# A change to a kernel

A Trainium2 kernel in Tile. Each change is traced through the code before it is run; then its result is given, and at the end why.

## The inputs

The reference program's inputs, by name, type and shape:

~~~text
x: float32 [2708, 128]
adj: float32 [2708, 2708]
L0_gnn_W: float32 [128, 128]
L0_gnn_b: float32 [128]
L1_gnn_Wq: float32 [1024, 128]
L1_gnn_Wk: float32 [1024, 128]
L1_gnn_Wv: float32 [1024, 128]
L1_gnn_Wo: float32 [128, 1024]
L2_gnn_W_n: float32 [128, 128]
L2_gnn_b_n: float32 [128]
L2_gnn_W_c: float32 [128, 128]
L2_gnn_b_c: float32 [128]
L2_gnn_gamma: float32 [128]
L2_gnn_beta: float32 [128]
L3_gnn_weight: float32 [128, 128]
L3_gnn_bias: float32 [128]
L3_gnn_w1: float32 [128, 256]
L3_gnn_b1: float32 [128]
~~~

## The kernel

This version passes the check below. Parts that the changes do not touch are left out, as marked.

~~~python
from contextlib import ExitStack
import concourse.bass as bass
import concourse.tile as tile
from concourse import mybir
from concourse.masks import make_identity
from concourse._compat import with_exitstack
FP = mybir.dt.float32
AF = mybir.ActivationFunctionType
ALU = mybir.AluOpType
AX = mybir.AxisListType
PSUM = bass.MemoryType.PSUM
DRAM = bass.MemoryType.DRAM
P = 128
BK = 512
HEAD = 8
GRP = 4
SLOT = 32
KS = 16
ROOM = (16, 9, 8, 7, 7, 7, 6, 6, 6, 5, 5, 5, 5, 4, 4, 4, 4, 3, 3, 3, 2, 2)
I32 = mybir.dt.int32
U32 = mybir.dt.uint32
HF = mybir.dt.float16
Q_UP, K_UP, MOST = 2.0**13, 2.0**8, 2.0**15
MAX_ADJ = 37
MAX_LOGIT = 0.3
ALPHA = 0.3835537994
LOGIT = 1 / (ALPHA * Q_UP * K_UP)
POLY = (2.6071958561, 3.3987033779, 2.9538204677, 1.9332496968)
def _cuts(n, w):
    return [(s, min(w, n - s)) for s in range(0, n, w)]
# ... lines 31 to 53 left out
):
    nc = tc.nc
    N, C = x.shape
    assert C == P
    HD = wq.shape[0]
    assert HD == C * HEAD
    KC = HD // P
    NG = C // GRP
    rows = _cuts(N, P)
    NT = len(rows)
    NF = N // P
    REM = N - NF * P
    cols = _cuts(N, BK)
    NC = len(cols)
    assert NC <= 6
    assert NT == len(ROOM)
    EPS = 1e-5
    const = ctx.enter_context(tc.tile_pool(name="const", bufs=1))
    keep = ctx.enter_context(tc.tile_pool(name="keep", bufs=1))
    dram = ctx.enter_context(tc.tile_pool(name="dram", bufs=1, space=DRAM))
    ident = const.tile([P, P], FP, name="ident")
    make_identity(nc, ident)
    ident_h = const.tile([P, P], HF, name="ident_h")
    nc.vector.tensor_copy(ident_h, ident)
    ones = const.tile([P, P], FP, name="ones")
    nc.gpsimd.memset(ones, 1.0)
    eps = const.tile([P, 1], FP, name="eps")
    nc.gpsimd.memset(eps, EPS)
    x_sb = keep.tile([P, NT, C], FP, name="x_sb")
    deg = keep.tile([P, NT], FP, name="deg")
    nc.gpsimd.memset(deg, 1.0)
    adjT = dram.tile([N, N], FP, name="adjT")
    REC = 2 * KS + 1
    rec = keep.tile([P, NT, REC], I32, name="rec")
# ... lines 88 to 92 left out
    srt = keep.tile([P, NT, REC], I32, name="srt")
# ... lines 94 to 96 left out
    list_d = dram.tile([N, REC], I32, name="list_d")
    full = keep.tile([P, 1], FP, name="full")
    amin = keep.tile([P, NT], FP, name="amin")
    nc.gpsimd.memset(amin, 0.0)
    ovf = keep.tile([1, 1], I32, name="ovf")
    few = keep.tile([P, 1], FP, name="few")
    def neighbours(t, sz, a):
        nc.vector.tensor_reduce(amin[:sz, t : t + 1], a[:sz], axis=AX.X, op=ALU.min)
        yield
        for i in range(0, KS, 8):
            v = nval[:sz, t, i : i + 8]
            nc.vector.max(v, a[:sz])
            yield
            nc.vector.max_index(nbr[:sz, t, i : i + 8].bitcast(U32), v, a[:sz])
            yield
            if i + 8 < KS:
                nc.vector.match_replace(a[:sz], v, a[:sz], 0.0)
                yield
    def load_rows(eng, dst, src):
        if NF:
            eng.dma_start(dst[:, :NF], src[: NF * P].rearrange("(t p) c -> p t c", p=P))
        if REM:
            eng.dma_start(dst[:REM, NF], src[NF * P :])
    def store_rows(eng, dst, src):
        if NF:
            eng.dma_start(dst[: NF * P].rearrange("(t p) c -> p t c", p=P), src[:, :NF])
        if REM:
            eng.dma_start(dst[NF * P :], src[:REM, NF])
    load_rows(nc.sync, x_sb, x)
    def row_of(pool, src, name):
        r = pool.tile([1, src.shape[0]], FP, name=name)
        nc.sync.dma_start(r, src.rearrange("(o c) -> o c", o=1))
        return r
    def column_of(pool, src, name):
        r = pool.tile([src.shape[0], 1], FP, name=name)
        nc.sync.dma_start(r, src.rearrange("(c o) -> c o", o=1))
        return r
    def transposed(pool, work, ps, src, name):
        r, c = src.shape
        nr, ncc = r // P, c // P
        nat = work.tile([P, nr, c], FP, name=f"{name}_nat", tag="w_nat")
        nc.sync.dma_start(nat, src.rearrange("(t p) c -> p t c", p=P))
        dst = pool.tile([P, ncc, r], FP, name=name)
        for j in range(ncc):
            for i0, iw in _cuts(nr, 4):
                pt = ps.tile([P, BK], FP, name="w_ps", tag="tr")
# ... lines 143 to 146 left out
                nc.vector.tensor_copy(dst[:, j, i0 * P : (i0 + iw) * P], pt[:, : iw * P])
        return dst
    def norm_relu(pool, ps, name):
        h = pool.tile([P, NT, C], FP, name=f"h_{name}")
        hT = pool.tile([C, N], FP, name=f"hT_{name}")
        mv = pool.tile([P, NT, 2], FP, name=f"mv_{name}")
        nc.gpsimd.memset(mv, 1.0)
        for t, (_, sz) in enumerate(rows):
            st = pool.tile([P, nc.vector.BN_STATS_DIM], FP, name="ln_st", tag="ln_st", bufs=3)
            nc.vector.bn_stats(st[:sz], x_sb[:sz, t])
            nc.vector.bn_aggr(mv[:sz, t], st[:sz])
        rstd = pool.tile([P, NT], FP, name=f"rstd_{name}")
# ... lines 159 to 166 left out
        for t0, tw in _cuts(NT, 4):
            pt = ps.tile([P, BK], FP, name="ln_ps", tag="tr")
# ... lines 169 to 175 left out
            nc.vector.tensor_copy(hT[:, s0 : s0 + w], pt[:, :w])
        return h, hT
    with ExitStack() as ph:
        lp = ph.enter_context(tc.tile_pool(name="l0", bufs=1))
        ap = ph.enter_context(tc.tile_pool(name="l0_adj", bufs=3))
        tp = ph.enter_context(tc.tile_pool(name="l0_adjT", bufs=3))
        ps = ph.enter_context(tc.tile_pool(name="l0_ps", bufs=4, space=PSUM))
        pm = ph.enter_context(tc.tile_pool(name="l0_pm", bufs=2, space=PSUM))
        w0_sb = lp.tile([C, C], FP, name="w0_sb")
        nc.sync.dma_start(w0_sb, w0)
        b0_sb = row_of(lp, b0, "b0_sb")
        for t, (r0, sz) in enumerate(rows):
            a = ap.tile([P, N], FP, name="a_nat")
            nc.sync.dma_start(a[:sz], adj[r0 : r0 + sz])
            nc.vector.reduce_sum(deg[:sz, t : t + 1], a[:sz], axis=AX.X)
            at = tp.tile([P, NT, P], FP, name="a_tr")
            for m0, mw in _cuts(NT, 4):
                pt = ps.tile([P, 4, P], FP, name="a_ps", tag="tr")
# ... lines 194 to 197 left out
                if whole:
                    if (m0 // 4) % 2:
                        nc.vector.tensor_copy(at[:, m0 : m0 + whole, :sz], pt[:, :whole, :sz])
                    else:
                        nc.scalar.copy(at[:, m0 : m0 + whole, :sz], pt[:, :whole, :sz])
                if whole < mw:
                    nc.scalar.copy(at[:REM, NF, :sz], pt[:REM, whole, :sz])
            store_rows(nc.gpsimd, adjT[:, r0 : r0 + sz], at[:, :, :sz])
        h, hT = norm_relu(lp, ps, "0")
        dinv = lp.tile([P, NT], FP, name="dinv")
# ... lines 208 to 210 left out
        fc = lp.tile([P, NT, C], FP, name="fc")
        for t, (r0, sz) in enumerate(rows):
            pf = pm.tile([P, C], FP, name="fc_ps", tag="mm")
            nc.tensor.matmul(pf[:sz], hT[:, r0 : r0 + sz], w0_sb, start=True, stop=False)
            nc.tensor.matmul(pf[:sz], ones[0:1, :sz], b0_sb, start=False, stop=True)
            nc.vector.tensor_scalar_mul(fc[:sz, t], pf[:sz], dinv[:sz, t : t + 1])
        for t, (r0, sz) in enumerate(rows):
            at = tp.tile([P, NT, P], FP, name="a_tr")
            load_rows(nc.sync, at[:, :, :sz], adjT[:, r0 : r0 + sz])
            po = pm.tile([P, C], FP, name="l0_o", tag="mm")
            for m, (_, mz) in enumerate(rows):
                nc.tensor.matmul(
                    po[:sz], at[:mz, m, :sz], fc[:mz, m], start=m == 0, stop=m == NT - 1
                )
            nc.vector.scalar_tensor_tensor(
                x_sb[:sz, t], po[:sz], dinv[:sz, t : t + 1], x_sb[:sz, t], ALU.mult, ALU.add
            )
    VW = HEAD + 1
    QKV = 3 * HEAD + 1
    q_at, k_at, v_at = (slice(i * HEAD, (i + 1) * HEAD) for i in range(3))
    qkv_c = dram.tile([P, N + 1, QKV], FP, name="qkv_c")
    o_c = dram.tile([P, N, HEAD], FP, name="o_c")
    KW = NF * P + P
    q_n = dram.tile([N, C, HEAD], FP, name="q_n")
    kv_n = dram.tile([N, C, 2 * HEAD], FP, name="kv_n")
    more_n = dram.tile([N, C, VW], FP, name="more_n")
    o_g = dram.tile([NG, P, GRP * NT * VW], FP, name="o_g")
    def runs(d, t0, n=P):
        sh, r = d * N % P, d * N // P + t0
        if sh + n <= P:
            return [(0, n, sh, r)]
        return [(0, P - sh, sh, r), (P - sh, n, 0, r + 1)]
    def from_heads(eng, dst, src, d, t0, nt, n=P):
        for p0, p1, c, r in runs(d, t0, n):
            eng.dma_start(dst[p0:p1], src[c : c + p1 - p0, r : r + nt])
    def to_heads(eng, dst, src, d, t0, nt, n=P):
        for p0, p1, c, r in runs(d, t0, n):
            eng.dma_start(dst[c : c + p1 - p0, r : r + nt], src[p0:p1])
    top = keep.tile([P, 4], FP, name="top")
    most2 = keep.tile([P, 2, C], FP, name="most2")
    x1_d = dram.tile([N, C], FP, name="x1_d")
    store_rows(nc.sync, x1_d, x_sb)
    with ExitStack() as ph:
        lp = ph.enter_context(tc.tile_pool(name="l1p", bufs=1))
        wk_pool = ph.enter_context(tc.tile_pool(name="l1w", bufs=2))
        op = ph.enter_context(tc.tile_pool(name="l1o", bufs=2))
        ps = ph.enter_context(tc.tile_pool(name="l1p_ps", bufs=2, space=PSUM))
        pm = ph.enter_context(tc.tile_pool(name="l1p_pm", bufs=6, space=PSUM))
        def by_head(src, name):
            nat = wk_pool.tile([P, KC, C], FP, name=f"{name}_nat", tag="w_nat")
            nc.sync.dma_start(nat, src.rearrange("(t p) c -> p t c", p=P))
            dst = lp.tile([P, HEAD, C], FP, name=name)
            for i0, iw in _cuts(KC, 4):
                pt = ps.tile([P, BK], FP, name="w_ps", tag="tr")
# ... lines 265 to 270 left out
                )
            return dst
        wT = [
            by_head(w, f"wT{i}")
# ... lines 275 to 277 left out
        zero = lp.tile([P, QKV], FP, name="zero")
        nc.gpsimd.memset(zero, 0.0)
        nc.sync.dma_start(qkv_c[:, N], zero)
        for c0, cw in cols:
            ot = op.tile([P, BK, QKV], FP, name="qkv")
            nc.gpsimd.memset(ot[:, :, 3 * HEAD :], 1.0)
            for i in range(3):
                for e in range(HEAD):
                    pq = pm.tile([P, BK], FP, name="qkv_ps", tag="mm")
                    nc.tensor.matmul(
                        pq[:, :cw], wT[i][:, e], hT[:, c0 : c0 + cw], start=True, stop=True
                    )
                    scale = (ALPHA * C**-0.5 * Q_UP, K_UP, 1.0)[i]
# ... lines 291 to 296 left out
    def load_wo(lp, wk_pool, ps, tag):
        wo_nat = wk_pool.tile([P, HD], FP, name="wo_nat", tag=tag)
        nc.sync.dma_start(wo_nat, wo)
        wo_h = wo_nat.rearrange("p (c k) -> p k c", k=HEAD)
        woT = lp.tile([P, HEAD, C], FP, name="woT")
        for k0, kw in _cuts(HEAD, 4):
            pt = ps.tile([P, 4, C], FP, name="wo_ps", tag="tr")
            for k in range(kw):
                nc.tensor.transpose(pt[:, k], wo_h[:, k0 + k], ident)
            nc.vector.tensor_copy(woT[:, k0 : k0 + kw], pt[:, :kw])
        return woT
    def project_out(op, ps, woT, t):
        r0, sz = rows[t]
        o = op.tile([P, P, HEAD], FP, name="o_cr", tag="tmp")
# ... lines 311 to 314 left out
        po = ps.tile([P, C], FP, name="l1_o", tag="tr")
# ... lines 316 to 321 left out
    NB = -(-N // BK)
    BW = -(-N // NB // 2) * 2
    blocks = [min(b * BW, N - BW) for b in range(NB)]
    assert N % 2 == 0
    CH = 3
    with ExitStack() as ph:
        lp = ph.enter_context(tc.tile_pool(name="l1_c", bufs=1))
        knp = ph.enter_context(tc.tile_pool(name="l1_kn", bufs=1))
        kp = ph.enter_context(tc.tile_pool(name="l1_k", bufs=2))
        lg = ph.enter_context(tc.tile_pool(name="l1_lg", bufs=4))
        big = ph.enter_context(tc.tile_pool(name="l1_big", bufs=3))
        tm = ph.enter_context(tc.tile_pool(name="l1_tm", bufs=2))
        sm = ph.enter_context(tc.tile_pool(name="l1_sm", bufs=2))
        ps_l = ph.enter_context(tc.tile_pool(name="l1_psl", bufs=2, space=PSUM))
        ps_o = ph.enter_context(tc.tile_pool(name="l1_pso", bufs=1, space=PSUM))
        ps_t = ph.enter_context(tc.tile_pool(name="l1_pst", bufs=1, space=PSUM))
        LAG = 6
        cw = lp.tile([P, NT, KS], FP, name="c_w")
        HT = 12
        def split(raw, his, los):
            four = knp.tile([P, HT, GRP, 4, HEAD], HF, name="four", tag="four")[:, : raw.shape[2]]
            f = [four[:, :, :, e].rearrange("p t i k -> p i t k") for e in range(4)]
            for e in his:
                nc.vector.tensor_copy(f[e], raw)
            for e in los:
                nc.gpsimd.tensor_tensor(f[e], raw, f[his[0]], ALU.subtract)
            return four
        def prepare(g, got):
            raw = kp.tile([P, GRP, NT, QKV], FP, name="raw")
            rest = kp.tile([P, GRP, SLOT], FP, name="v_rest")
            nc.gpsimd.memset(rest, 0.0)
            for i in range(GRP):
                d = g * GRP + i
                from_heads(nc.sync, raw[:, i], qkv_c, d, 0, NT)
            if REM:
                for i in range(GRP):
                    for p0, p1, c, r in runs(g * GRP + i, NF, REM):
                        o = SLOT * i
                        nc.sync.dma_start(
                            rest[o + p0 : o + p1, i : i + 1, :VW],
                            qkv_c[c : c + p1 - p0, r : r + 1, 2 * HEAD :],
                        )
            yield
            yield
            kT = kp.tile([P, KW], HF, name="kT")
            qT = kp.tile([P, N], HF, name="qT")
            got.append((kT, qT, raw, rest))
            for e, at in enumerate((q_at, k_at)):
                sq = knp.tile([P, GRP, NT, HEAD], FP, name="sq", tag="four")
                nc.gpsimd.tensor_tensor(sq, raw[:, :, :, at], raw[:, :, :, at], ALU.mult)
                n2 = sm.tile([P, GRP, NT], FP, name="n2")
                yield
                nc.vector.reduce_sum(n2, sq, axis=AX.X)
                nc.vector.tensor_reduce(
                    most2[:, e, g * GRP : (g + 1) * GRP], n2, axis=AX.X, op=ALU.max
                )
                yield
            nc.gpsimd.memset(kT[:, NF * P :], 0.0)
            for at, his, los, dst in ((k_at, (0, 1), (2, 3), kT), (q_at, (0, 2), (1, 3), qT)):
                for m0, mw in _cuts(NT, 4):
                    if m0 % HT == 0:
                        four = split(raw[:, :, m0 : min(NT, m0 + HT), at], his, los)
                        yield
                        yield
                    pt = ps_t.tile([P, BK], HF, name="f_ps", tag="tr")
                    for m in range(mw):
                        mz = rows[m0 + m][1]
                        nc.tensor.transpose(
                            pt[:, m * P : m * P + mz],
                            four[:mz, m0 % HT + m].rearrange("p i e k -> p (i e k)"),
                            ident_h[:mz, :mz],
                        )
                    w = min(NF - m0, mw) * P
                    if dst is qT:
                        w = min(N - m0 * P, mw * P)
                    nc.vector.tensor_copy(dst[:, m0 * P : m0 * P + w], pt[:, :w])
                    if dst is kT and w < mw * P:
                        for i in range(GRP):
                            b = slice(SLOT * i, SLOT * (i + 1))
                            o = NF * P + SLOT * i
                            nc.vector.tensor_copy(kT[b, o : o + REM], pt[b, w : w + REM])
                    yield
        def sums(g, oT):
            ro = lp.tile([P, NT, GRP, VW], FP, name="o_raw")
            for m0, mw in _cuts(NT, 4):
                pt = ps_t.tile([P, 4, GRP, SLOT], FP, name="o_ps", tag="tr")
                for m in range(mw):
# ... lines 409 to 411 left out
                    )
                w = min(NF - m0, mw)
                nc.vector.tensor_copy(ro[:, m0 : m0 + w], pt[:, :w, :, :VW])
                if w < mw:
                    nc.vector.tensor_copy(ro[:REM, NF], pt[:REM, w, :, :VW])
                yield
            flat = ro.rearrange("p t i k -> p (t i k)")
            w = NF * GRP * VW
            nc.sync.dma_start(o_g[g, :, :w], flat[:, :w])
            if REM:
                nc.sync.dma_start(o_g[g, :REM, w:], flat[:REM, w:])
            yield
        def by_node(g):
            raw = big.tile([P, GRP, NT, QKV], FP, name="n_raw", tag="big")
# ... lines 426 to 428 left out
            kv = lp.tile([P, NT, GRP, 2, HEAD], FP, name="n_kv", tag="n_kv")
            qn = lp.tile([P, NT, GRP, HEAD], FP, name="n_q")
# ... lines 431 to 448 left out
        def search(t):
            r0, sz = rows[t]
            a = big.tile([P, N], FP, name="an", tag="big")
            nc.sync.dma_start(a[:sz], adj[r0 : r0 + sz])
            yield "loaded"
            yield from neighbours(t, sz, a)
        def ahead(gens):
            gens = list(gens)
            next(gens[0])
            yield
            for a, b in zip(gens, gens[1:] + [None]):
                for n, _ in enumerate(a):
                    yield
                    if n == 0 and b is not None:
                        next(b)
                        yield
        def in_order():
            B = KS + 1
            cnt = sm.tile([P, NT], FP, name="s_cnt")
            on = lp.tile([P, NT, KS], FP, name="s_on", tag="r_on")
            nc.vector.tensor_scalar(on, nval, 0.0, None, ALU.is_gt)
            nc.vector.reduce_sum(cnt, on, axis=AX.X)
            ki = tm.tile([P, B, NT], I32, name="s_ki", tag="tmp")
            nc.gpsimd.iota(ki, pattern=[[-1, B], [0, NT]], base=KS, channel_multiplier=0)
            ui = tm.tile([P, P], I32, name="s_ui", tag="c_q")
            nc.gpsimd.iota(ui, pattern=[[1, P]], base=0, channel_multiplier=-1)
            yield
            up = tm.tile([P, P], FP, name="s_up", tag="c_q")
            nc.vector.tensor_copy(up, ui)
            nc.vector.tensor_scalar(up, up, 0.0, None, ALU.is_gt)
            is_in = tm.tile([P, B, NT], FP, name="s_in", tag="tmp")
# ... lines 480 to 485 left out
            W = B * NT
            pt = ps_t.tile([P, BK], FP, name="s_tot", tag="tr")
            nc.tensor.matmul(pt[:, :W], ones, flat_in, start=True, stop=True)
            acc = [big.tile([P, W], FP, name=f"s_acc{i}", tag="big") for i in range(2)]
            nc.vector.memset(acc[0][:, :1], 0.0)
            nc.vector.tensor_copy(acc[0][:, 1:], pt[:, : W - 1])
            pt = ps_t.tile([P, BK], FP, name="s_pre", tag="tr")
            nc.tensor.matmul(pt[:, :W], up, flat_in, start=True, stop=True)
            pre = big.tile([P, W], FP, name="s_before", tag="big")
            nc.vector.tensor_copy(pre, pt[:, :W])
            yield
            a, b = acc
            w = 1
            while w < W:
                nc.vector.tensor_copy(b[:, :w], a[:, :w])
                nc.vector.tensor_tensor(b[:, w:], a[:, w:], a[:, : W - w], ALU.add)
# ... lines 502 to 506 left out
            place = sm.tile([P, NT], FP, name="s_place")
# ... lines 508 to 510 left out
            at = sm.tile([P, NT], I32, name="s_at")
            nc.vector.tensor_copy(at, place)
            yield
            for t, (_, sz) in enumerate(rows):
                nc.gpsimd.indirect_dma_start(
                    out=list_d,
                    out_offset=bass.IndirectOffsetOnAxis(ap=at[:sz, t : t + 1], axis=0),
                    in_=rec[:sz, t],
                    in_offset=None,
# ... lines 520 to 525 left out
            over = lp.tile([P, NT, KS], FP, name="s_over", tag="r_on")
# ... lines 527 to 535 left out
        S = 2
        def from_neighbours():
# ... lines 538 to 540 left out
            nc.vector.tensor_scalar_add(cw, cw, -1.0)
            todo = [(t, s0, w) for t in range(NT) for s0, w in _cuts(ROOM[t], S)]
            qs, kvs, cs, accs = {}, {}, {}, {}
            done = []
            def load(b):
                t, s0, w = todo[b]
                r0, sz = rows[t]
                if s0 == 0:
                    qs[t] = tm.tile([P, C, HEAD], FP, name="c_q", tag="c_q")
# ... lines 550 to 555 left out
                kvs[b] = big.tile([P, S, C, 2, HEAD], FP, name="c_kv", tag="big")
# ... lines 557 to 565 left out
            def logits(b):
                t, s0, w = todo[b]
                sz = rows[t][1]
                cs[b] = sm.tile([P, S, C], FP, name="c_c")
                for e in range(w):
                    z = tm.tile([P, C, HEAD], FP, name="c_z", tag="tmp")
                    nc.vector.tensor_tensor(
                        z[:sz], kvs[b][:sz, e, :, 0], qs[t][:sz], ALU.mult
                    )
                    yield
                    nc.vector.reduce_sum(cs[b][:sz, e], z[:sz], axis=AX.X)
                    yield
            def values(b):
                t, s0, w = todo[b]
                r0, sz = rows[t]
                c, kv = cs.pop(b), kvs.pop(b)
                if s0 == 0:
                    accs[t] = lp.tile([P, C, VW], FP, name="c_acc", tag="n_kv")
# ... lines 584 to 590 left out
                for e in range(w):
                    first = s0 + e == 0
                    z = acc[:, :, :HEAD]
                    if not first:
                        z = tm.tile([P, C, HEAD], FP, name="c_z", tag="tmp")
# ... lines 596 to 612 left out
                if s0 + w == ROOM[t]:
                    done.append(t)
            def store():
                while done:
                    t = done.pop()
                    sz = rows[t][1]
                    nc.gpsimd.indirect_dma_start(
                        out=more_n.rearrange("n c k -> n (c k)"),
                        out_offset=bass.IndirectOffsetOnAxis(ap=s_row[:sz, t], axis=0),
                        in_=accs.pop(t)[:sz].rearrange("p c k -> p (c k)"),
                        in_offset=None,
                    )
            load(0)
            yield
            for b in range(len(todo) + 1):
                if b + 1 < len(todo):
                    load(b + 1)
                    yield
                if b < len(todo):
                    yield from logits(b)
                store()
                if b:
                    yield from values(b - 1)
                if b < len(todo):
                    t, _, w = todo[b]
                    sz = rows[t][1]
                    nc.scalar.activation(cs[b][:sz, :w], cs[b][:sz, :w], AF.Exp, scale=LOGIT)
# ... lines 640 to 642 left out
        def normalise(g):
            w = GRP * VW
            ro = tm.tile([P, NT, GRP, VW], FP, name="r_raw", tag="tmp")
            co = tm.tile([P, NT, GRP, VW], FP, name="r_more", tag="c_q")
            flat = ro.rearrange("p t i k -> p (t i k)")
            nc.sync.dma_start(flat[:, : NF * w], o_g[g, :, : NF * w])
            if REM:
                nc.sync.dma_start(flat[:REM, NF * w :], o_g[g, :REM, NF * w :])
            hs = slice(g * GRP, (g + 1) * GRP)
            load_rows(
# ... lines 653 to 659 left out
            rs = sm.tile([P, NT, GRP], FP, name="r_rs")
            on = lp.tile([P, GRP, NT, HEAD], FP, name="r_on")
            for t0, nt, sz in ((0, NF, P), (NF, 1, REM)):
                if not (nt and sz):
                    continue
                ts = slice(t0, t0 + nt)
# ... lines 666 to 677 left out
        def by_turns(a, b):
            gens = [a, b]
            while gens:
                for gen in list(gens):
                    try:
                        next(gen)
                        yield
                    except StopIteration:
                        gens.remove(gen)
        first = by_turns(
            ahead(search(t) for t in range(NT)), ahead(by_node(g) for g in range(NG))
# ... lines 689 to 691 left out
        for t, (r0, sz) in enumerate(rows):
            need = min((((r0 + sz) * P - 1) // N) // GRP, NG - 1)
            while done <= need:
                beside.append((normalise(done), done))
                done += 1
            beside.append((project_out(tm, ps_t, woT, t), need))
        def step(gens, summed):
            while gens and gens[0][1] < summed:
                try:
                    next(gens[0][0])
                    return True
                except StopIteration:
                    gens.pop(0)
        def run(gen):
            for _ in gen:
                pass
        last_t = NF if REM else NF - 1
        waiting = []
        def times_values(at_least):
            while len(waiting) > at_least:
                g, b, t, _, _ = waiting[0]
                n = GRP if t < NF else 1
                if len(waiting) < n + at_least:
                    return
                if t == 0:
                    accs.append(ps_o.tile([P, BK], FP, name="acc"))
                acc = accs[-1]
                _, _, raw, rest = got[g]
                flat = raw.rearrange("p i t k -> p (i t k)")
                for _ in range(n):
                    _, _, _, i, p = waiting.pop(0)
                    for j in [i] if t < NF else range(GRP):
                        o = (j * NT + t) * QKV + 2 * HEAD
                        nc.tensor.matmul(
                            acc[SLOT * j : SLOT * (j + 1), :BW],
                            flat[:, o : o + SLOT] if t < NF else rest[:, j],
                            p,
                            start=t == 0,
                            stop=t == last_t,
                        )
                if t == last_t:
                    if b == 0:
                        oTs.append(kp.tile([P, N], FP, name="oT", bufs=1))
                    nc.vector.tensor_copy(
                        oTs[g][:, blocks[b] : blocks[b] + BW], acc[:, :BW]
                    )
                    if b == NB - 1:
                        soon.insert(0, (sums(g, oTs[g]), -1))
        def logits_of(g, b, t, i, out):
            kT, qT = got[g][:2]
            r = slice(SLOT * i, SLOT * (i + 1)) if t < NF else slice(0, P)
            nc.tensor.matmul(
                out,
                kT[r, t * P : (t + 1) * P],
                qT[r, blocks[b] : blocks[b] + BW],
                start=True,
                stop=True,
            )
        class Polynomial:
            def __init__(self, g, b, t):
                self.at = g, b, t
                self.todo = set(range(GRP))
                xt = big.tile([P, 2, GRP, BW], FP, name="xt", tag="big")
                self.x, self.p = xt[:, 0], xt[:, 1]
                self.steps = self.evaluate()
            def take(self, busy):
                free = self.todo - busy
                if not free:
                    return
                i = max(free)
                self.todo.remove(i)
                pt = ps_t.tile([P, BK], FP, name="x_ps", tag="tr")
                logits_of(*self.at, i, pt[:, :BW])
                nc.vector.tensor_scalar_mul(self.x[:, i], pt[:, :BW], 1 / (Q_UP * K_UP))
            def evaluate(self):
                x, p = (a.rearrange("p i n -> p (i n)") for a in (self.x, self.p))
                t = x
                for c in POLY[::-1]:
                    nc.vector.scalar_tensor_tensor(p, t, c, x, ALU.add, ALU.mult)
                    t = p
                    yield
                nc.gpsimd.tensor_scalar_add(p, p, 1.0)
                yield
            def step(self):
                return not self.todo and next(self.steps, "done") == "done"
            def finish(self):
                while self.todo:
                    self.take(set())
                while not self.step():
                    pass
        got, oTs, accs = [], [], []
        soon = []
        AWAY = (3, 9)
        away = {}
        plan = []
        def stream():
            for g in range(NG):
                for b in range(NB):
                    mine = away.pop((g, b), {})
                    plan[:] = [e for e in plan if e[:2] != (g, b)]
                    for t in range(NF):
                        if t in mine:
                            yield g, b, t, None, mine[t]
                            continue
                        for i in range(GRP):
                            yield g, b, t, i, None
                    if REM:
                        yield g, b, NF, 0, None
        with tc.manual_schedule():
            run(prepare(0, got))
            src = stream()
            live = None
            n = 0
            more = True
            while more:
                chunk = []
                while len(chunk) < CH:
                    it = next(src, None)
                    if it is None:
                        more = False
                        break
                    g, b, t, i, poly = it
                    if (b, t, i) == (0, 0, 0):
                        while len(got) <= g or (soon and g):
                            if not step(soon, 0):
                                break
                        if g + 1 < NG:
                            soon.append((prepare(g + 1, got), -1))
                    if (t, i) == (0, 0) and beside[0][1] >= 0:
                        nxt = (g, b + 1) if b + 1 < NB else (g + 1, 0)
                        if nxt[0] < NG:
                            away[nxt] = {}
                            plan += [(*nxt, a) for a in AWAY]
                    if i is None:
                        poly.finish()
                        if poly is live:
                            live = None
                        chunk.append((g, b, t, None, poly))
                        if sum(e[3] is not None for e in chunk) == 0:
                            waiting += [(g, b, t, e, poly.p[:, e]) for e in range(GRP)]
                            chunk.pop()
                        continue
                    chunk.append((g, b, t, i, None))
                    if sum(e[3] is not None for e in chunk) == CH:
                        break
                if not chunk:
                    break
                mine = [e for e in chunk if e[3] is not None]
                k = len(mine)
                s = ps_l.tile([P, CH, BK], FP, name="sT")
                p = lg.tile([P, CH, BW], FP, name="p")
                for e, (g, b, t, i, _) in enumerate(mine):
                    logits_of(g, b, t, i, s[:, e, :BW])
                if live is None and plan:
                    g, b, t = plan[0]
                    if len(got) > g:
                        plan.pop(0)
                        live = Polynomial(g, b, t)
                        away[g, b][t] = live
                busy = {e[3] for e in mine} if all(e[2] < NF for e in mine) else set(range(GRP))
                if live is not None and live.todo:
                    live.take(busy)
                elif live is not None and n % 4 and live.step():
                    live = None
                nc.scalar.activation(p[:, :k], s[:, :k, :BW], AF.Exp, scale=LOGIT)
                e = 0
                for g, b, t, i, poly in chunk:
                    if i is None:
                        waiting += [(g, b, t, j, poly.p[:, j]) for j in range(GRP)]
                    else:
                        waiting.append((g, b, t, i, p[:, e]))
                        e += 1
                times_values(LAG)
                g = mine[0][0]
                n += 1
                if n % 4 == 0:
                    if not step(soon, 0) and first is None:
                        step(beside, max(g - 1, 0))
                elif n % 4 == 2 and soon and len(soon) > 1:
                    step(soon, 0)
                elif first is not None:
                    if n % 4 == 2:
                        continue
                    try:
                        next(first)
                    except StopIteration:
                        first = None
                elif n % 4 != 2:
                    step(beside, max(g - 1, 0))
            times_values(0)
            while step(soon, 0):
                pass
            while step(beside, NG):
                pass
    with ExitStack() as ph:
        gp = ph.enter_context(tc.tile_pool(name="l1g", bufs=1))
        gw = ph.enter_context(tc.tile_pool(name="l1g_w", bufs=2))
        g_l = ph.enter_context(tc.tile_pool(name="l1g_l", bufs=1, space=PSUM))
        g_t = ph.enter_context(tc.tile_pool(name="l1g_t", bufs=1, space=PSUM))
        g_o = ph.enter_context(tc.tile_pool(name="l1g_o", bufs=1, space=PSUM))
        q_f = dram.tile([N, P, HEAD], FP, name="q_f")
        k_f = dram.tile([N, P, HEAD], FP, name="k_f")
        v_f = dram.tile([N, P, VW], FP, name="v_f")
        o_f = dram.tile([N, P, HEAD], FP, name="o_f")
        nc.vector.memset(top, 0.0)
        p2 = gp.tile([C, 2], FP, name="p2")
        for e in range(2):
            pt = g_t.tile([P, BK], FP, name="g_tr", tag="tr")
# ... lines 900 to 907 left out
        pt = g_t.tile([P, BK], FP, name="g_tr", tag="tr")
        nc.tensor.transpose(pt[:4, :P], top, ident)
        t4 = gp.tile([4, 1], FP, name="top4")
        nc.vector.tensor_reduce(t4, pt[:4, :P], axis=AX.X, op=ALU.max)
        pt = g_t.tile([P, BK], FP, name="g_tr", tag="tr")
        nc.tensor.transpose(pt[:1, :4], t4, ident[:4, :4])
        bnd = gp.tile([1, 6], FP, name="bound")
# ... lines 915 to 924 left out
        pt = g_t.tile([P, BK], FP, name="g_tr", tag="tr")
        nc.tensor.matmul(pt[:, :1], ones[0:1], bnd[:, 5:6], start=True, stop=True)
        nc.vector.tensor_copy(few, pt[:, :1])
        nc.vector.tensor_tensor(bnd[:, 4:5], bnd[:, 4:5], bnd[:, 5:6], ALU.mult)
        flag = gp.tile([1, 2], I32, name="flag")
# ... lines 930 to 935 left out
        with tc.For_i(0, once):
            for r0, sz in rows:
                for at, dst in ((0, q_f), (HEAD, k_f), (2 * HEAD, v_f)):
                    b = gw.tile([P, P, dst.shape[2]], FP, name="bounce", tag="b")
                    nc.sync.dma_start(
                        b[:, :sz], qkv_c[:, r0 : r0 + sz, at : at + dst.shape[2]]
                    )
                    nc.sync.dma_start(dst[r0 : r0 + sz].rearrange("r c h -> c r h"), b[:, :sz])
        def flat(src):
            return src.rearrange("r c h -> (r c) h")
        with tc.For_i(0, heads) as d:
            nat = []
            for src in (q_f, k_f, v_f):
                a = gp.tile([P, NT, src.shape[2]], FP, name=f"g_nat{len(nat)}")
                f = flat(src)[bass.ds(d * N, N)]
                load_rows(nc.sync, a, f)
                nat.append(a)
            q, k, v = nat
            kT = gp.tile([HEAD, N], FP, name="g_kT")
            for t, (r0, sz) in enumerate(rows):
                pt = g_t.tile([P, BK], FP, name="g_tr", tag="tr")
                nc.tensor.transpose(pt[:HEAD, :sz], k[:sz, t], ident[:sz, :sz])
                nc.vector.tensor_copy(kT[:, r0 : r0 + sz], pt[:HEAD, :sz])
            o = gp.tile([P, NT, HEAD], FP, name="g_o")
            for t, (r0, sz) in enumerate(rows):
                an = gw.tile([P, N], FP, name="g_adj")
                nc.sync.dma_start(an[:sz], adj[r0 : r0 + sz])
                pt = g_t.tile([P, BK], FP, name="g_tr", tag="tr")
                nc.tensor.transpose(pt[:HEAD, :sz], q[:sz, t], ident[:sz, :sz])
                qT = gw.tile([HEAD, P], FP, name="g_qT")
                nc.vector.tensor_copy(qT[:, :sz], pt[:HEAD, :sz])
                pl = g_l.tile([P, NC, BK], FP, name="g_l")
                for c, (c0, cw) in enumerate(cols):
                    nc.tensor.matmul(
                        pl[:sz, c, :cw], qT[:, :sz], kT[:, c0 : c0 + cw], start=True, stop=True
                    )
                    nc.vector.scalar_tensor_tensor(
# ... lines 973 to 979 left out
                mx = gw.tile([P, 1], FP, name="g_mx")
# ... lines 981 to 983 left out
                po = g_o.tile([P, VW], FP, name="g_acc")
                for m, (m0, mz) in enumerate(rows):
                    pt = g_t.tile([P, BK], FP, name="g_tr", tag="tr")
# ... lines 987 to 989 left out
                    pT = gw.tile([P, P], FP, name="g_pT")
# ... lines 991 to 994 left out
                rs = gw.tile([P, 1], FP, name="g_rs")
# ... lines 996 to 998 left out
        with tc.For_i(0, once):
            for r0, sz in rows:
                b = gw.tile([P, P, HEAD], FP, name="bounce", tag="b")
# ... lines 1002 to 1008 left out
    with ExitStack() as ph:
        lp = ph.enter_context(tc.tile_pool(name="l2", bufs=1))
        wk_pool = ph.enter_context(tc.tile_pool(name="l2w", bufs=2))
        ap = ph.enter_context(tc.tile_pool(name="l2_adj", bufs=4))
        ps = ph.enter_context(tc.tile_pool(name="l2_ps", bufs=2, space=PSUM))
# ... lines 1014 to 1021 left out
        di = lp.tile([P, NT], FP, name="di")
# ... lines 1023 to 1025 left out
        diB = lp.tile([P, N], FP, name="diB")
        for t, (r0, sz) in enumerate(rows):
            dg = lp.tile([P, P], FP, name="dg", tag="dg", bufs=2)
            nc.vector.tensor_scalar_mul(dg[:sz, :sz], ident[:sz, :sz], di[:sz, t : t + 1])
            pd = ps.tile([P, BK], FP, name="d_ps", tag="tr")
            nc.tensor.matmul(pd[:, :sz], ones[:sz], dg[:sz, :sz], start=True, stop=True)
            nc.scalar.copy(diB[:, r0 : r0 + sz], pd[:, :sz])
        ag = lp.tile([C, N], FP, name="ag")
        with tc.tile_pool(name="l2_pa", bufs=1, space=PSUM) as pa:
            pg = pa.tile([C, NC, BK], FP, name="pg")
            for t, (r0, sz) in enumerate(rows):
                a = ap.tile([P, N], FP, name="a2")
# ... lines 1038 to 1047 left out
        y = lp.tile([C, N], FP, name="y2")
        st = lp.tile([C, NC, nc.vector.BN_STATS_DIM], FP, name="bn_st")
        for c, (c0, cw) in enumerate(cols):
            py = ps.tile([P, BK], FP, name="y_ps", tag="tr")
            nc.tensor.matmul(
                py[:, :cw], wnT[:, 0], ag[:, c0 : c0 + cw], start=True, stop=False
            )
            nc.tensor.matmul(
                py[:, :cw], wcT[:, 0], hT[:, c0 : c0 + cw], start=False, stop=True
            )
            nc.scalar.activation(y[:, c0 : c0 + cw], py[:, :cw], AF.Identity, bias=bias)
            nc.vector.bn_stats(st[:, c], y[:, c0 : c0 + cw])
        mv = lp.tile([C, 2], FP, name="bn_mv")
        nc.vector.bn_aggr(mv, st.rearrange("p c k -> p (c k)"))
        rstd = lp.tile([C, 1], FP, name="bn_rstd")
        nc.scalar.activation(rstd, mv[:, 1:2], AF.Sqrt, bias=eps)
        nc.vector.reciprocal(rstd, rstd)
        for c, (c0, cw) in enumerate(cols):
# ... lines 1066 to 1068 left out
            for t, (r0, sz) in enumerate(rows):
                if c0 <= r0 < c0 + cw:
                    pt = ps.tile([P, BK], FP, name="y_tr", tag="tr")
                    nc.tensor.transpose(pt[:sz, :C], y[:, r0 : r0 + sz], ident)
                    nc.vector.tensor_tensor(x_sb[:sz, t], x_sb[:sz, t], pt[:sz, :C], ALU.add)
    gate_d = dram.tile([N + 1, 2 * C], FP, name="gate_d")
    own_d = dram.tile([N, 2 * C], FP, name="own_d")
    with ExitStack() as ph:
        lp = ph.enter_context(tc.tile_pool(name="l3", bufs=1))
        w3_sb = lp.tile([C, C], FP, name="w3_sb")
# ... lines 1079 to 1081 left out
        bn = lp.tile([P, NT, C], FP, name="bn")
        more = lp.tile([P, NT, C], FP, name="more")
        nc.gpsimd.memset(more, 0.0)
        with tc.tile_pool(name="l3w", bufs=1) as wk_pool, tc.tile_pool(
            name="l3_pw", bufs=4, space=PSUM
        ) as ps, tc.tile_pool(name="l3_tab", bufs=4) as tp:
            w1T = transposed(lp, wk_pool, ps, w1, "w1T")
            h, hT = norm_relu(lp, ps, "3")
            for t, (r0, sz) in enumerate(rows):
                pw = ps.tile([P, BK], FP, name="ab_ps", tag="tr")
# ... lines 1092 to 1101 left out
                g = tp.tile([P, 2, C], FP, name="tab")
# ... lines 1103 to 1106 left out
            z = tp.tile([1, 2 * C], FP, name="tab_z")
            nc.vector.memset(z, 0.0)
            nc.sync.dma_start(gate_d[N : N + 1], z)
        def gated(pool, own, sz, idx, val, k):
            g = pool.tile([P, KS, 2 * C], FP, name="g")[:, :k]
# ... lines 1112 to 1118 left out
            z = pool.tile([P, KS, C], FP, name="z")[:, :k]
# ... lines 1120 to 1123 left out
            c = pool.tile([P, KS], FP, name="c")[:, :k]
# ... lines 1125 to 1131 left out
        with tc.tile_pool(name="l3_more", bufs=2) as mp, tc.tile_pool(
            name="l3_once", bufs=1
        ) as m1, tc.tile_pool(name="l3_mps", bufs=1, space=PSUM) as ps:
            revj = m1.tile([P, N], FP, name="revj")
            last = m1.tile([P, NT], FP, name="last")
            count = m1.tile([P, NT], FP, name="count")
# ... lines 1138 to 1140 left out
            with tc.For_i(0, nc.values_load(ovf, min_val=0, max_val=1)):
                ri = mp.tile([P, N], I32, name="key")
                nc.gpsimd.iota(ri, pattern=[[-1, N]], base=N, channel_multiplier=0)
                nc.vector.tensor_copy(revj, ri)
                for t, (r0, sz) in enumerate(rows):
                    key = mp.tile([P, N], FP, name="key")
# ... lines 1147 to 1149 left out
            most = mp.tile([P, 1], FP, name="most")
            nc.vector.tensor_reduce(most, count, axis=AX.X, op=ALU.max)
            pt = ps.tile([P, BK], FP, name="most_ps", tag="most_ps")
            nc.tensor.transpose(pt[:1, :P], most, ident)
            n_f = mp.tile([1, 1], FP, name="n_f")
            nc.vector.tensor_reduce(n_f, pt[:1, :P], axis=AX.X, op=ALU.max)
            nc.vector.tensor_scalar_add(n_f, n_f, 7.0)
            n_i = mp.tile([1, 1], I32, name="n_i")
# ... lines 1158 to 1160 left out
            with tc.For_i(0, rounds):
                for t, (r0, sz) in enumerate(rows):
                    key = mp.tile([P, N], FP, name="key")
# ... lines 1164 to 1170 left out
                    m = mp.tile([P, 8], FP, name="key_m")
                    nc.vector.max(m[:sz], key[:sz])
                    nc.vector.tensor_copy(last[:sz, t : t + 1], m[:sz, 7:8])
                    f = mp.tile([P, 8], FP, name="col_f")
                    idx = mp.tile([P, 8], I32, name="idx")
                    ent = mp.tile([P, 8], I32, name="ent")
                    val = mp.tile([P, 8], FP, name="val")
                    nc.vector.tensor_scalar(f[:sz], m[:sz], -1.0, float(N), ALU.mult, ALU.add)
                    nc.vector.tensor_copy(idx[:sz], f[:sz])
                    row = mp.tile([P, 1], I32, name="row_i")
                    nc.gpsimd.iota(row, pattern=[[0, 1]], base=r0, channel_multiplier=1)
                    base = mp.tile([P, 1], FP, name="row_f")
# ... lines 1183 to 1198 left out
                    e = mp.tile([P, C], FP, name="extra")
# ... lines 1200 to 1203 left out
            with tc.For_i(0, nc.values_load(ovf, min_val=0, max_val=1)):
                for t, (r0, sz) in enumerate(rows):
                    pt = ps.tile([P, BK], FP, name="more_ps", tag="most_ps")
                    nc.tensor.transpose(pt[:, :sz], more[:sz, t], ident[:sz, :sz])
                    mT = mp.tile([C, P], FP, name="more_T")
                    nc.vector.tensor_copy(mT[:, :sz], pt[:, :sz])
                    pt = ps.tile([P, BK], FP, name="more_ps", tag="most_ps")
# ... lines 1211 to 1214 left out
        gp = ph.enter_context(tc.tile_pool(name="l3_g", bufs=4))
        ready = []
        def scatter():
            t, ot = ready.pop(0)
            sz = rows[t][1]
            nc.gpsimd.indirect_dma_start(
                out=out,
                out_offset=bass.IndirectOffsetOnAxis(ap=s_row[:sz, t], axis=0),
                in_=ot[:sz],
                in_offset=None,
            )
        sm = ph.enter_context(tc.tile_pool(name="l3_sm", bufs=2))
        ps = ph.enter_context(tc.tile_pool(name="l3_ps", bufs=3, space=PSUM))
        pm = ph.enter_context(tc.tile_pool(name="l3_pm", bufs=3, space=PSUM))
        for t, (_, sz) in enumerate(rows):
            row = bass.IndirectOffsetOnAxis(ap=s_row[:sz, t], axis=0)
            own = gp.tile([P, 2 * C], FP, name="own")
# ... lines 1232 to 1236 left out
            pu = ps.tile([C, P], FP, name="sup_ps")
# ... lines 1238 to 1241 left out
            su = sm.tile([C, P], FP, name="sup")
            nc.scalar.copy(su[:, :sz], pu[:, :sz])
            po = pm.tile([P, C], FP, name="l3_o")
            nc.tensor.matmul(po[:sz], su[:, :sz], w3_sb, start=True, stop=False)
            nc.tensor.matmul(po[:sz], ones[0:1, :sz], b3_sb, start=False, stop=True)
            ot = gp.tile([P, C], FP, name="o3")
# ... lines 1248 to 1253 left out
_INS = [
# ... lines 1255 to 1258 left out
def kernel(**inputs):
# ... lines 1260 to 1266 left out
    for name in _INS:
        a = _np.ascontiguousarray(inputs[name])
        arrays[f"in_{name}_dram"] = a
        args.append(
            nc.dram_tensor(
# ... lines 1272 to 1274 left out
    args.append(
        nc.dram_tensor("out_0_dram", inputs["x"].shape, FP, kind="ExternalOutput").ap()
# ... lines 1277 to 1282 left out
~~~

## The check

Each version is built for the chip and then run in the instruction-level simulator with its race detector on. The run must end, and the outputs must be finite and agree with the reference within bounds. A version can fail by a data race, a semaphore race, a deadlock, NaN or inf, wrong values, a read of memory that it has not written, or a refusal by the build. The simulator fills memory that was never written with NaN and refuses most reads of bytes that still belong to an earlier tile. Tile gives a tile its slot at its first write; tiles of one tag take their slots in the order in which the code first writes them, while other ready work may be reordered; a deadlock over slots is found when the kernel is built. The race detector takes semaphore waits and drains, with what follows from them, as order. Queue order serves between TensorE's matmuls and transposes, except in the row-tile case below; on another engine it does not order a compute instruction's write after an earlier compute instruction's read, whatever the distance. It also counts as data races, when nothing orders them, two engines on one PSUM bank and 32-partition quadrant, reads included; two matmuls from different row tiles of one tiling mode into one bank and quadrant; and two Pool instructions in which different Q7 cores both read or both write the same 16 partitions, the cores being counted from each operand's start partition. A wait on an engine's compute instruction covers its earlier compute instructions. Most reads of SBUF or PSUM bytes last written under another tensor's name are refused, padding included.

## Change 1, to the kernel above

~~~diff
--- before.py
+++ after.py
@@ -328,7 +328,7 @@
         lp = ph.enter_context(tc.tile_pool(name="l1_c", bufs=1))
         knp = ph.enter_context(tc.tile_pool(name="l1_kn", bufs=1))
         kp = ph.enter_context(tc.tile_pool(name="l1_k", bufs=2))
-        lg = ph.enter_context(tc.tile_pool(name="l1_lg", bufs=4))
+        lg = ph.enter_context(tc.tile_pool(name="l1_lg", bufs=6))
         big = ph.enter_context(tc.tile_pool(name="l1_big", bufs=3))
         tm = ph.enter_context(tc.tile_pool(name="l1_tm", bufs=2))
         sm = ph.enter_context(tc.tile_pool(name="l1_sm", bufs=2))
@@ -336,6 +336,7 @@
         ps_o = ph.enter_context(tc.tile_pool(name="l1_pso", bufs=1, space=PSUM))
         ps_t = ph.enter_context(tc.tile_pool(name="l1_pst", bufs=1, space=PSUM))
         LAG = 6
+        FIRST = 4
         cw = lp.tile([P, NT, KS], FP, name="c_w")
         HT = 12
         def split(raw, his, los):
@@ -707,12 +708,13 @@
                 pass
         last_t = NF if REM else NF - 1
         waiting = []
-        def times_values(at_least):
-            while len(waiting) > at_least:
+        def times_values(at_least, sets):
+            while len(waiting) > at_least and sets:
                 g, b, t, _, _ = waiting[0]
                 n = GRP if t < NF else 1
-                if len(waiting) < n + at_least:
+                if len(waiting) < n + at_least + (t == 0 and at_least) * FIRST:
                     return
+                sets -= t < NF
                 if t == 0:
                     accs.append(ps_o.tile([P, BK], FP, name="acc"))
                 acc = accs[-1]
@@ -757,12 +759,13 @@
             def take(self, busy):
                 free = self.todo - busy
                 if not free:
-                    return
+                    return False
                 i = max(free)
                 self.todo.remove(i)
                 pt = ps_t.tile([P, BK], FP, name="x_ps", tag="tr")
                 logits_of(*self.at, i, pt[:, :BW])
                 nc.vector.tensor_scalar_mul(self.x[:, i], pt[:, :BW], 1 / (Q_UP * K_UP))
+                return True
             def evaluate(self):
                 x, p = (a.rearrange("p i n -> p (i n)") for a in (self.x, self.p))
                 t = x
@@ -781,7 +784,7 @@
                     pass
         got, oTs, accs = [], [], []
         soon = []
-        AWAY = (3, 9)
+        AWAY = (3, 13)
         away = {}
         plan = []
         def stream():
@@ -800,8 +803,9 @@
         with tc.manual_schedule():
             run(prepare(0, got))
             src = stream()
-            live = None
             n = 0
+            live = []
+            last_x = 0
             more = True
             while more:
                 chunk = []
@@ -823,9 +827,9 @@
                             away[nxt] = {}
                             plan += [(*nxt, a) for a in AWAY]
                     if i is None:
-                        poly.finish()
-                        if poly is live:
-                            live = None
+                        print("USE",n,poly.at,poly.todo);poly.finish()
+                        if poly in live:
+                            live.remove(poly)
                         chunk.append((g, b, t, None, poly))
                         if sum(e[3] is not None for e in chunk) == 0:
                             waiting += [(g, b, t, e, poly.p[:, e]) for e in range(GRP)]
@@ -842,17 +846,15 @@
                 p = lg.tile([P, CH, BW], FP, name="p")
                 for e, (g, b, t, i, _) in enumerate(mine):
                     logits_of(g, b, t, i, s[:, e, :BW])
-                if live is None and plan:
-                    g, b, t = plan[0]
-                    if len(got) > g:
-                        plan.pop(0)
-                        live = Polynomial(g, b, t)
-                        away[g, b][t] = live
+                if plan and len(got) > plan[0][0] and (not live or not live[-1].todo):
+                    g, b, t = plan.pop(0)
+                    live.append(Polynomial(g, b, t)); print("POLY", n, g, b, t)
+                    away[g, b][t] = live[-1]
                 busy = {e[3] for e in mine} if all(e[2] < NF for e in mine) else set(range(GRP))
-                if live is not None and live.todo:
-                    live.take(busy)
-                elif live is not None and n % 4 and live.step():
-                    live = None
+                if live and n >= last_x + 3 and live[-1].take(busy):
+                    last_x = n
+                if live and n % 2 and live[0].step():
+                    live.pop(0)
                 nc.scalar.activation(p[:, :k], s[:, :k, :BW], AF.Exp, scale=LOGIT)
                 e = 0
                 for g, b, t, i, poly in chunk:
@@ -861,9 +863,10 @@
                     else:
                         waiting.append((g, b, t, i, p[:, e]))
                         e += 1
-                times_values(LAG)
+                times_values(LAG, 1 + (len(waiting) > LAG + 9))
                 g = mine[0][0]
                 n += 1
+                if (mine[0][1],mine[0][2],mine[0][3])==(0,0,0): print("G",n,g,[x[1] for x in soon])
                 if n % 4 == 0:
                     if not step(soon, 0) and first is None:
                         step(beside, max(g - 1, 0))
@@ -878,7 +881,7 @@
                         first = None
                 elif n % 4 != 2:
                     step(beside, max(g - 1, 0))
-            times_values(0)
+            times_values(0, len(waiting))
             while step(soon, 0):
                 pass
             while step(beside, NG):
~~~

### Trace

1. The diff, hunk by hunk.
- Pool `l1_lg` (tile `p`, [P, 3, BW] fp32, SBUF) goes from 4 to 6 buffers.
- New Python constant `FIRST = 4`.
- `times_values(at_least, sets)`: `sets` caps the groups taken per call, and a front entry with t == 0 needs an extra `(t == 0 and at_least) * FIRST` entries in `waiting`.
- `take` returns True or False.
- `AWAY` goes from (3, 9) to (3, 13).
- `live` becomes a list; `last_x` is added.
- A consumed polynomial is removed from the list; a print is added.
- A new `Polynomial` (tag `big`, 3 slots) may start once the newest has no `todo`; `take` comes at most every third chunk, `step` on odd n.
- The loop call is `times_values(LAG, 1 + (len(waiting) > LAG + 9))`; another print is added.
- The final call is `times_values(0, len(waiting))`.

2. Sizes. `ROOM` has 22 entries, so NT = 22 and N lies in 2689..2816. The tail writes `kT[b, o : o + REM]` inside slots of 32 columns, so N is about 2700, with NF = 21 if REM is nonzero. NB = 6 and BW is about 452. One `p` tile is 3 * 452 * 4 = 5424 bytes per partition, so two more add about 10.6 KiB. The printed tiles alive here come to roughly 192 KiB, with `big` at 3 * 16384 and `l1_k` near 51 KiB. The Trainium skill's page on SBUF gives about 208 KiB usable. Some tiles are not printed, but this sum shows no overflow.

3. Banks. `ps_l` is 2 tiles of 3 banks, `ps_o` 1 and `ps_t` 1: eight, unchanged. `sT` therefore has two slots.

4. Does `big` run out with several polynomials? A poly is planned only when `beside[0][1] >= 0`; the head of `beside` is built in unprinted lines. In steady state a block has 77 ordinary items, about 26 chunks. At block start (b,3) and (b,13) are held and (b+1,3) is the third. If the block starts on a chunk boundary and no older poly has `todo` left, takes at chunks 0, 3, 6, 9 see free groups 3, 0, 1, 2, so (b+1,13) starts near chunk 10. The poly at t = 3 enters `waiting` near chunk 4. Whether it has left by chunk 10 depends on `times_values`, which is run next.

5. The threshold in `times_values`. The line is `if len(waiting) < n + at_least + (t == 0 and at_least) * FIRST: return`. In Python `t == 0 and at_least` yields `at_least` itself when t is 0, so with LAG = 6 the term is 6 * 4 = 24, not 4. For a front entry with t == 0 and n = GRP = 4, the call returns until `len(waiting)` is 4 + 6 + 24 = 34. For 0 < t < NF the term is False * 4 = 0 and the need is 10.

6. First trips by hand, g = 0, b = 0. `prepare(0, got)` has run to its end, `away` is empty, and every chunk has three ordinary items.
- Chunk 1: items (t=0, i=0,1,2); `p` slot 1; `waiting` = 3; return.
- Chunk 2: 6 entries, slot 2; `len > 6` is false.
- Chunk 3: 9 entries, slot 3; 9 < 34, return.
- Chunks 4, 5, 6: 12, 15, 18 entries, slots 4, 5, 6; all return.
- Chunk 7 needs a seventh `p`. All six tiles still have entries in `waiting`, and no value matmul has been written.
- Chunks 8 to 11: 24, 27, 30, 33 entries; still below 34.
- Chunk 12: 36 entries; the first value matmuls are emitted here. `sets` is 2 because 36 > 15; a larger `sets` does not help earlier chunks because the threshold before the return does not contain it.

7. Could a slot of `p` be freed another way? Its only readers are the matmuls with `p` as moving operand inside `times_values`. Those of chunk 1's tile come after chunk 12's activation in the code. Chunk 7's `nc.scalar.activation(p[:, :k], ...)` is that tile's first write and so the point where it needs a slot. Under `tc.manual_schedule()` the code order governs on each engine, so TensorE reaches those matmuls only after the logits of chunks 8 to 12.

8. Would the machine get round it if the activation merely waited? Activation 7 waits for the first value matmuls on TensorE. Before these, TensorE has the logits of chunks 8 to 12. `sT` has two slots: chunk 9's logits need the slot of chunk 7's `sT`, which only activation 7 reads and releases. The Trainium skill's page on TensorE states that matmuls start and complete in program order, so the value matmuls cannot pass chunk 9's logits. The cycle is activation 7 -> value matmuls -> logits of chunk 9 -> activation 7. It closes on every schedule.

9. Do six buffers cover the threshold if the count is off by a poly or a short chunk? 34 entries at three a chunk need 12 tiles; six hold 18. No polynomial can fill the gap in block (0, 0), since `mine = away.pop((g, b), {})` is empty there.

10. Remaining places. `take` with an empty `todo` returns False. `finish` on an exhausted generator gets "done" from `next`. `poly in live` compares identity. For a poly of (g+1, 0), `prepare` has 26 trips and columns 0..451 of `qT` are written by trip 19; about 28 trips pass before block 5, so its reads follow the writes. The final call passes `at_least` 0, so the extra term is 0, and `sets` is large enough to drain. The prints only write text at build time.

11. Unprinted parts of `by_node`, `in_order`, `from_neighbours` and others do not read `p` or `sT` tiles and do not bear on the cycle.

12. Weighing. The space sum and polynomial order show no fault before chunk 7. The product `(t == 0 and at_least) * FIRST` holds back value matmuls until 34 entries wait, while six `p` tiles carry 18. The slot cycle is certain from the first block, and the forecast is that the build finds a deadlock over the slots of `p` and `sT`.

Verdict before the run: it deadlocks (chance of passing: 3 in 100).

### Result

The version deadlocked.

~~~text
DeadlockException: Deadlock detected!
Tile p_2787 (needed by I-2791, InstActivation from kernel.py::858) is waiting for a slot of tag 'p' (without tag= or offset=, a tile's tag is its name) of pool 'l1_lg' (bufs=6); all of that tag's slots are held by p_2724, p_2732, p_2738, p_2752, p_2774, p_2781.
Tile sT_2801 (needed by I-2803, InstMatmult from kernel.py::745) is waiting for a slot of tag 'sT' (without tag= or offset=, a tile's tag is its name) of pool 'l1_psl' (bufs=2); all of that tag's slots are held by sT_2786, sT_2795.
Tile n_raw_3381 (needed by I-3382, InstDMACopy from kernel.py::245) is waiting for a slot of tag 'big' of pool 'l1_big' (bufs=3); all of that tag's slots are held by an_2807, an_3125, n_raw_3098.
If the tiles on a line above must be live at the same time, raise bufs= for their tag or give some of them another tag.
  line 1281, in kernel: with _tile.TileContext(nc) as tc:
~~~

## Trying a fix

Steps 5 to 8 found it: `p_2787`, needed by I-2791, is chunk 7's tile behind six held ones; `sT_2801`, needed by I-2803, is chunk 9's. The `big` line likely follows from this stall. The `FIRST` term must add 4, not 24, so the comparison needs a Boolean.

~~~diff
--- before.py
+++ after.py
@@ -713,5 +713,5 @@
                 g, b, t, _, _ = waiting[0]
                 n = GRP if t < NF else 1
-                if len(waiting) < n + at_least + (t == 0 and at_least) * FIRST:
+                if len(waiting) < n + at_least + (t == 0 and at_least > 0) * FIRST:
                     return
                 sets -= t < NF
~~~

The first group now needs 4 + 6 + 4 = 14 entries, reached in chunk 5 with 15. A stall leaves at most 13 entries, in at most five `p` tiles, so the sixth slot serves the next chunk. Risks are the three `big` slots once two polynomials overlap, the single `oT` slot, and the space total with unprinted tiles; by count each holds, since the polynomial at t = 3 leaves before the next one at 13 starts. Chance of passing: 85 in 100.

The patched version passed the check.

The run confirms that 14 entries build without a slot deadlock and pass; the patched version was not run on a chip. The patch cures the fault and gives up nothing of the change: `FIRST` now adds 4. "By count each holds" goes too far: the space total and the single `oT` slot were not counted in the try, and the pass settles them for this check. The `print` calls remain. No hunk was tested alone.

## Why change 1 failed

A tile gets its slot at its first write, and a slot is freed only after the readers of the tile that holds it; where each engine keeps its code order, a holdback may therefore not ask for so many entries that those readers stand behind work that waits for a tile beyond the pool's buffers. The first half is the check's own rule, and the second is implied by the message's slots that are still "held by" earlier tiles. Before the change the threshold was 10 for every full group, so a return left at most nine entries, in three of the four `p` tiles, and the fourth served the next chunk.

On a chip. The build stops while the instructions are being ordered, so no program exists and nothing reaches a chip.

The trace in hindsight. The forecast was right. Step 5 decided it by evaluating `t == 0 and at_least` as 6, and steps 6 and 8 carried it to the tiles that the message names. Step 8's "It closes on every schedule" rests on TensorE's instructions keeping their code order under `tc.manual_schedule()`, as step 7 has it; the page that it cites does not give that, since the program order there is the order they are issued in. Step 4 left open whether `big` runs out ("which is run next") and no later step returned to it; the patched version's pass settles it only for the threshold of 14. The pass does settle the space question of step 2, whose sum left out unprinted tiles, because the pools are the same. Step 7's "code order governs" under `tc.manual_schedule()` rested on a guess about the builder.

To carry over. When a change adds a holdback before a queue of tiles is consumed, evaluate the threshold with Python's real values (`and` returns an operand, not a truth value) and compare the entries it demands with what the pool's buffers can hold.
